# A change to a kernel

A Trainium2 kernel in raw Bass. Each change is traced through the code before it is run; then its result is given, and at the end why.

## The reference

~~~python
import numpy as np
import jax
import jax.numpy as jnp
def _softmax(x, axis=-1):
    return jax.nn.softmax(x, axis=axis)
def _gelu(x):
    return jax.nn.gelu(x, approximate=True)
def _silu(x):
    return jax.nn.silu(x)
def _sigmoid(x):
    return jax.nn.sigmoid(x)
def _layernorm(x, axis=-1, eps=1e-05):
    m = jnp.mean(x, axis=axis, keepdims=True)
    v = jnp.var(x, axis=axis, keepdims=True)
    return (x - m) / jnp.sqrt(v + eps)
def _scatter_add(tgt, idx, src, axis=0):
    return tgt.at[idx].add(src)
def _segment_sum(src, seg, n):
    return jax.ops.segment_sum(src, seg, n)
kernel_name = 'mk_macaron_d1_jaxref_r8_247ae2'
def setup_inputs(seed: int=0):
    np.random.seed(seed)
    _w = jnp.asarray
    def _L0_attn_setup():
        import jax, jax.numpy as jnp
        import numpy as np
        N_HEAD = 16
        def _phi(x):
            return jax.nn.silu(x) + 1.0
        key = jax.random.key(seed)
        ks = jax.random.split(key, 8)
        B, T, D = (8, 512, 128)
        s = 0.02
        return {'x': jax.random.normal(ks[0], (B, T, D), jnp.float32), 'Wq': jax.random.normal(ks[1], (D, D), jnp.float32) * s, 'bq': jax.random.normal(ks[2], (D,), jnp.float32) * s, 'Wk': jax.random.normal(ks[3], (D, D), jnp.float32) * s, 'Wv': jax.random.normal(ks[4], (D, D), jnp.float32) * s, 'bv': jax.random.normal(ks[5], (D,), jnp.float32) * s, 'Wo': jax.random.normal(ks[6], (D, D), jnp.float32) * s, 'bo': jax.random.normal(ks[7], (D,), jnp.float32) * s}
    _L0_attn_in = _L0_attn_setup()
    def _L0_ffn_setup():
        import jax, jax.numpy as jnp
        import numpy as np
        B, S, H = (2, 256, 128)
        E_ROUTED = 8
        TOP_K = 2
        I = 256
        key = jax.random.key(seed)
        ks = jax.random.split(key, 9)
        s = 0.02
        return {'x': jax.random.normal(ks[0], (B, S, H), dtype=jnp.float32), 'shared_gate': jax.random.normal(ks[1], (I, H), dtype=jnp.float32) * s, 'shared_up': jax.random.normal(ks[2], (I, H), dtype=jnp.float32) * s, 'shared_down': jax.random.normal(ks[3], (H, I), dtype=jnp.float32) * s, 'gate_w': jax.random.normal(ks[4], (E_ROUTED, H, I), dtype=jnp.float32) * s, 'up_w': jax.random.normal(ks[5], (E_ROUTED, H, I), dtype=jnp.float32) * s, 'down_w': jax.random.normal(ks[6], (E_ROUTED, I, H), dtype=jnp.float32) * s, 'router_w': jax.random.normal(ks[7], (E_ROUTED, H), dtype=jnp.float32) * s, 'routing_bias': jnp.zeros((E_ROUTED,), dtype=jnp.float32)}
    _L0_ffn_in = _L0_ffn_setup()
    _d = {'L0_attn_x': _L0_attn_in['x'], 'L0_attn_Wq': _L0_attn_in['Wq'], 'L0_attn_bq': _L0_attn_in['bq'], 'L0_attn_Wk': _L0_attn_in['Wk'], 'L0_attn_Wv': _L0_attn_in['Wv'], 'L0_attn_bv': _L0_attn_in['bv'], 'L0_attn_Wo': _L0_attn_in['Wo'], 'L0_attn_bo': _L0_attn_in['bo'], 'L0_ffn_shared_gate': _L0_ffn_in['shared_gate'], 'L0_ffn_shared_up': _L0_ffn_in['shared_up'], 'L0_ffn_shared_down': _L0_ffn_in['shared_down'], 'L0_ffn_gate_w': _L0_ffn_in['gate_w'], 'L0_ffn_up_w': _L0_ffn_in['up_w'], 'L0_ffn_down_w': _L0_ffn_in['down_w'], 'L0_ffn_router_w': _L0_ffn_in['router_w'], 'L0_ffn_routing_bias': _L0_ffn_in['routing_bias']}
    _x0 = _d['L0_attn_x']
    _d['L0_attn_x'] = jax.random.normal(jax.random.fold_in(jax.random.key(seed), 1), (32, 256, 128), dtype=_x0.dtype)
    del _x0
    return _d
def reference(L0_attn_x, L0_attn_Wq, L0_attn_bq, L0_attn_Wk, L0_attn_Wv, L0_attn_bv, L0_attn_Wo, L0_attn_bo, L0_ffn_shared_gate, L0_ffn_shared_up, L0_ffn_shared_down, L0_ffn_gate_w, L0_ffn_up_w, L0_ffn_down_w, L0_ffn_router_w, L0_ffn_routing_bias):
    def _L0_attn_ref(x, Wq, bq, Wk, Wv, bv, Wo, bo):
        import jax, jax.numpy as jnp
        import numpy as np
        N_HEAD = 16
        def _phi(x):
            return jax.nn.silu(x) + 1.0
        B, T, D = x.shape
        H = N_HEAD
        Dh = D // H
        scale = Dh ** (-0.25)
        q = x @ Wq.T + bq
        k = x @ Wk.T
        v = x @ Wv.T + bv
        q = q.reshape(B, T, H, Dh).transpose(0, 2, 1, 3) * scale
        k = k.reshape(B, T, H, Dh).transpose(0, 2, 1, 3) * scale
        v = v.reshape(B, T, H, Dh).transpose(0, 2, 1, 3)
        phi_q = _phi(q)
        phi_k = _phi(k)
        kv = jnp.einsum('bhtd,bhte->bhde', phi_k, v)
        out = jnp.einsum('bhtd,bhde->bhte', phi_q, kv)
        wv = out.transpose(0, 2, 1, 3).reshape(B, T, D)
        return wv @ Wo.T + bo
    def _L0_ffn_ref(x, shared_gate, shared_up, shared_down, gate_w, up_w, down_w, router_w, routing_bias):
        import jax, jax.numpy as jnp
        import numpy as np
        B, S, H = (2, 256, 128)
        E_ROUTED = 8
        TOP_K = 2
        I = 256
        b, s, h = x.shape
        shared = jnp.einsum('bsi,hi->bsh', jax.nn.silu(jnp.einsum('bsh,ih->bsi', x, shared_gate)) * jnp.einsum('bsh,ih->bsi', x, shared_up), shared_down)
        logits = jnp.einsum('bsh,eh->bse', x, router_w) + routing_bias
        probs = jax.nn.sigmoid(logits)
        scores, indices = jax.lax.top_k(probs, TOP_K)
        scores = scores / jnp.sum(scores, axis=-1, keepdims=True)
        t = b * s
        xf = x.reshape(t, h)
        idx = indices.reshape(t, TOP_K)
        sc = scores.reshape(t, TOP_K)
        w = jnp.zeros((t, E_ROUTED), dtype=x.dtype)
        w = w.at[jnp.arange(t)[:, None], idx].add(sc)
        g = jax.nn.silu(jnp.einsum('th,ehi->tei', xf, gate_w))
        u = jnp.einsum('th,ehi->tei', xf, up_w)
        combined = jnp.einsum('tei,eih,te->th', g * u, down_w, w)
        return shared + combined.reshape(b, s, h)
    x = L0_attn_x
    x = x + 0.5 * _L0_ffn_ref(_layernorm(x, axis=-1), L0_ffn_shared_gate, L0_ffn_shared_up, L0_ffn_shared_down, L0_ffn_gate_w, L0_ffn_up_w, L0_ffn_down_w, L0_ffn_router_w, L0_ffn_routing_bias)
    x = x + _L0_attn_ref(_layernorm(x, axis=-1), L0_attn_Wq, L0_attn_bq, L0_attn_Wk, L0_attn_Wv, L0_attn_bv, L0_attn_Wo, L0_attn_bo)
    x = x + 0.5 * _L0_ffn_ref(_layernorm(x, axis=-1), L0_ffn_shared_gate, L0_ffn_shared_up, L0_ffn_shared_down, L0_ffn_gate_w, L0_ffn_up_w, L0_ffn_down_w, L0_ffn_router_w, L0_ffn_routing_bias)
    return x
_drawn_inputs = setup_inputs
def setup_inputs(seed=0):
    import zlib
    import numpy as np
    out = dict(_drawn_inputs(seed))
    spreads = {'L0_ffn_routing_bias': (0.0, 0.8)}
    factors = {'L0_attn_bq': 22.833,
     'L0_attn_bo': 8.0,
     'L0_ffn_shared_gate': 8.0,
     'L0_ffn_shared_up': 8.0,
     'L0_ffn_shared_down': 8.0,
     'L0_ffn_gate_w': 8.0,
     'L0_ffn_up_w': 8.0,
     'L0_ffn_down_w': 8.0,
     'L0_ffn_router_w': 8.0}
    for name, (base, spread) in spreads.items():
        noise = np.random.default_rng([zlib.crc32(name.encode()), seed]).standard_normal(out[name].shape)
        drawn = base * np.exp(spread * noise) if base else spread * noise
        out[name] = jnp.asarray(drawn.astype(out[name].dtype))
    for name, factor in factors.items():
        out[name] = (out[name] * factor).astype(out[name].dtype)
    return out
~~~

## The kernel

This version passes the check below. Parts that the changes do not touch are left out, as marked.

~~~python
from contextlib import ExitStack
import concourse.bass as bass
from concourse import mybir
F32 = mybir.dt.float32
F32R = mybir.dt.float32r
BF16 = mybir.dt.bfloat16
I32 = mybir.dt.int32
ALU = mybir.AluOpType
ACT = mybir.ActivationFunctionType
AX_X = mybir.AxisListType.X
P = 128
SUB = 4
# ... lines 13 to 27 left out
OUT_RING = 12
# ... lines 29 to 90 left out
def wait_count(eng, sem, value):
    if value > 0:
        eng.wait_ge(sem, value)
def macaron(nc, x_in, w_experts, router_wT, routing_bias, w_attn, bq, bv, bo, out):
    tokens = x_in.shape[0]
    tiles = TILES
# ... lines 97 to 105 left out
    y_rows = nc.dram_tensor("y_rows", (nobody + PAD_BLOCKS * ROWS, P), F32, kind="Internal").ap()
    y_tiles = y_rows[0:nobody].rearrange("(n w p s) d -> n p w (s d)", w=PICKS, p=P, s=SUB)
    with ExitStack() as ctx:
        def sb(name, shape, dt=F32):
            return ctx.enter_context(nc.sbuf_tensor(name, shape, dt))
        def bank(name):
            return ctx.enter_context(nc.psum_tensor(name, [P, 512], F32))
        def sem(name):
            return ctx.enter_context(nc.semaphore(name))
        def ring(n, name, shape, dt=F32):
            return [sb(f"{name}{i}", shape, dt) for i in range(n)]
        def sems(n, name):
            return [sem(f"{name}{i}") for i in range(n)]
# ... lines 119 to 122 left out
        w_gu = sb("w_gu", [P, EXPERTS, 2, 2 * INNER], F32R)
        w_dn = sb("w_dn", [P, EXPERTS, HALVES, P])
        slot_gu = two("slot_gu", [P, 2, 2 * INNER], F32R)
        shared_raw = sb("shared_raw", [P, 2 * INNER])
        attn_raw = sb("attn_raw", [P, 4 * P])
        wo = attn_raw[:, 3 * P:4 * P]
        router_raw = sb("router_raw", [P, ROUTED])
        router_parts = sb("router_parts", [P, 2 * ROUTED], F32R)
        router_hi, router_lo = router_parts[:, 0:ROUTED], router_parts[:, ROUTED:2 * ROUTED]
        bias_b = sb("bias_b", [P, ROUTED])
        bq_col = sb("bq_col", [P, 1])
        bq_scaled = sb("bq_scaled", [P, 1])
        bv_b = sb("bv_b", [P, P])
        bo_rows = sb("bo_rows", [2, P])
        bo_hi = sb("bo_hi", [2, P], F32R)
        bo_lo = sb("bo_lo", [2, P])
        bo_first = sb("bo_first", [2, P])
        bo_parts = sb("bo_parts", [2, P], F32R)
        ones_rows = sb("ones_rows", [2, P], F32R)
        ident = sb("ident", [P, P])
        before = sb("before", [P, P], BF16)
        all_ones = sb("all_ones", [P, P], BF16)
        head_mask = sb("head_mask", [P, P])
        ones = sb("ones", [P, P])
        widths = (tiles * PICKS * SUB, ROUTED, cells + 3 * ROUTED, 1, ROUTED, PAD_BLOCKS * JS)
        starts = [sum(widths[:i]) for i in range(len(widths))]
        phi_q = two("phi_q", [P, TT])
        counting_i = phi_q[1][:].bitcast(I32)[:, 0:sum(widths)]
        counting = sb("counting", [P, sum(widths)])
        def part(a, i):
            return a[:, starts[i]:starts[i] + widths[i]]
        region_start, cell_expert, slot_number, falling, nobody_numbers = [part(counting, i) for i in range(1, 6)]
# ... lines 155 to 229 left out
        def result_rows(f, s):
            return send_pairs(f, RESULTS_TILE + s % OUT_RING // 4)[:, JS * (s % 4):JS * (s % 4 + 1), 0:P]
# ... lines 232 to 238 left out
        kvo_sb = sb("kvo_sb", [P, 2, P])
# ... lines 240 to 245 left out
        def proj_bank(t, k):
            return (u_bank if (3 * t + k) % 2 else g_bank)[0 if t == 0 else 1]
        kv_bank, kvo_bank = rank_bank[:, 0:2 * P], rank_bank[:, 2 * P:4 * P]
        att_bank = shared_bank
        ranks_at = [rank_bank[:, 0:(MOST + 1) * ROUTED],
                    route_bank[:, 2 * MOST * ROUTED:(3 * MOST + 1) * ROUTED]]
        x_first, x_some, x_rest = sem("x_first"), sem("x_some"), sem("x_rest")
        router_loaded, attn_loaded, down_loaded = sem("router_loaded"), sem("attn_loaded"), sem("down_loaded")
        w_loaded = sems(2, "w_loaded")
        memsets, consts_ready, counted, pad_ready = sem("memsets"), sem("consts_ready"), sem("counted"), sem("pad_ready")
        counting_ready, cleared, pool_cleared = sem("counting_ready"), sem("cleared"), sem("pool_cleared")
        split_hi, split_lo = sem("split_hi"), sem("split_lo")
        bq_ready, ones_ready, bo_ready = sem("bq_ready"), sem("ones_ready"), sem("bo_ready")
        stats_done, norm_step, rstd_done = sem("stats_done"), sem("norm_step"), sem("rstd_done")
        xn_done, send_xn_done = sem("xn_done"), sem("send_xn_done")
        xT_psum, xT_hi_done, xT_lo_done = sem("xT_psum"), sem("xT_hi_done"), sem("xT_lo_done")
        logits_psum, route_step, score_silu_done = sem("logits_psum"), sem("route_step"), sem("score_silu_done")
        ranks_psum, send_copied, filled_reset = sem("ranks_psum"), sem("send_copied"), sem("filled_reset")
        numbers_ready, row_tail_done = sem("numbers_ready"), sem("row_tail_done")
        cells_ready, tables_loaded = sem("cells_ready"), sem("tables_loaded")
        sent = sems(SEND_RING, "sent")
        table_step, padded, nobody_region = sem("table_step"), sem("padded"), sem("nobody_region")
        gu_psum, silu_done, h_done = sem("gu_psum"), sem("silu_done"), sem("h_done")
        shared_psum, shared_added = sem("shared_psum"), sem("shared_added")
        rows_loaded, slot_gu_done = sems(ROW_RING, "rows_loaded"), sem("slot_gu_done")
        slot_xT_psum, slot_hi_done, slot_lo_done = sem("slot_xT_psum"), sem("slot_hi_done"), sem("slot_lo_done")
        slot_g_psum, slot_u_psum = sem("slot_g_psum"), sem("slot_u_psum")
        slot_silu_done, slot_h_done, slot_y_psum = sem("slot_silu_done"), sem("slot_h_done"), sem("slot_y_psum")
        y_to_done, y_out_done = sem("y_to_done"), sem("y_out_done")
        mixed_w_loaded, mixed_ready = sems(2, "mixed_w_loaded"), sem("mixed_ready")
        y_sent = sems(OUT_RING, "y_sent")
        y_loaded = sems(Y_RING, "y_loaded")
        first_added, both_added = sem("first_added"), sem("both_added")
        proj_psum = sem("proj_psum")
        q_silu_done, k_silu_done, v_done = sem("q_silu_done"), sem("k_silu_done"), sem("v_done")
        phi_q_done, phi_k_done = sem("phi_q_done"), sem("phi_k_done")
        kv_psum, kv_done, kvo_psum, kvo_done = sem("kv_psum"), sem("kv_done"), sem("kvo_psum"), sem("kvo_done")
        att_psum, x_attended = sem("att_psum"), sem("x_attended")
        stored = sem("stored")
# ... lines 285 to 287 left out
        def x_tile(t):
            return x[:, t, :]
# ... lines 290 to 302 left out
        def by_sub(bank_):
            return bank_.rearrange("p (j d) -> p j d", j=SUB)
# ... lines 305 to 367 left out
        def _(sp):
            sp.dma_start(x[:, 0, :].rearrange("p (b n) -> p b n", b=2), x_view[0]).then_inc(x_first, 16)
            sp.dma_start(router_raw[:], router_wT).then_inc(router_loaded, 16)
            sp.dma_start(bias_b[:], routing_bias.partition_broadcast(P)).then_inc(router_loaded, 16)
            sp.dma_start(w_raw[0][:], w_experts[0, :, 0:2 * INNER]).then_inc(w_loaded[0], 16)
            for t in range(1, 4):
                sp.dma_start(x[:, t, :].rearrange("p (b n) -> p b n", b=2), x_view[t]).then_inc(x_some, 16)
            sp.dma_start(w_dn[:].rearrange("p e c n -> p e (c n)"),
                         w_experts[:, :, 2 * INNER:].rearrange("e p n -> p e n")).then_inc(down_loaded, 16)
            for t in range(4, tiles):
                sp.dma_start(x[:, t, :].rearrange("p (b n) -> p b n", b=2), x_view[t]).then_inc(x_rest, 16)
            sp.dma_start(attn_raw[:], w_attn).then_inc(attn_loaded, 16)
            sp.dma_start(shared_raw[:], w_experts[0, :, 0:2 * INNER]).then_inc(attn_loaded, 16)
            sp.dma_start(bq_col[:], bq).then_inc(attn_loaded, 16)
            sp.dma_start(bv_b[:], bv.partition_broadcast(P)).then_inc(attn_loaded, 16)
            sp.dma_start(bo_rows[:], bo.partition_broadcast(2)).then_inc(attn_loaded, 16)
            for e in range(1, EXPERTS):
                wait_count(sp, split_lo, 0 if e == 1 else split_expert(e - 2))
                sp.dma_start(w_raw[e % 2][:], w_experts[e, :, 0:2 * INNER]).then_inc(w_loaded[e % 2], 16)
                if e == 2:
                    sp.wait_ge(pad_ready, 1)
                    sp.dma_start(x_rows[ROUTED * region:].rearrange("(b p j) d -> p b (j d)", p=P, j=JS),
                                 nobody_pad.rearrange("p b j d -> p b (j d)")).then_inc(nobody_region, 16)
            def load_tables(f, first, last):
                sp.wait_ge(table_step, f * TABLE_STEPS + (FIRST_TABLE if first == 0 else TABLE_STEPS))
                for k, table in enumerate((row_table, w_table)):
                    sp.dma_start(table[0:1, first:last], slot_int[first:last, k:k + 1]).then_inc(tables_loaded, 16)
            def load_rows(f, s):
                n = slot_of(f, s)
# ... lines 397 to 417 left out
            def load_picks(f, t):
# ... lines 419 to 421 left out
                for m in range(last - OUT_RING + 1, last + 1):
                    sp.wait_ge(y_sent[m % OUT_RING], y_sent_count(m))
# ... lines 424 to 477 left out
        def _(pool):
# ... lines 479 to 486 left out
            pool.memset(ident[:], 0.0).then_inc(memsets, 1)
            pool.wait_ge(memsets, 1)
            pool.affine_select(out=ident[:], in_=ident[:], compare_op=ALU.not_equal, fill=1.0, base=0,
                               pattern=[[-1, P]], channel_multiplier=1).then_inc(consts_ready, 1)
            pool.memset(head_mask[:], 1.0).then_inc(memsets, 1)
            pool.memset(ones[:], 1.0).then_inc(ones_ready, 1)
# ... lines 493 to 496 left out
            pool.affine_select(out=before[:], in_=before[:], compare_op=ALU.is_ge, fill=0.0, base=-1,
                               pattern=[[1, P]], channel_multiplier=-1).then_inc(consts_ready, 1)
# ... lines 499 to 502 left out
            pool.affine_select(out=heads, in_=heads, compare_op=ALU.is_ge, fill=0.0, base=HEAD - 1,
                               pattern=[[HEAD, HEADS], [0, HEAD]], channel_multiplier=-1).then_inc(consts_ready, 1)
# ... lines 505 to 525 left out
                        pool.indirect_dma_start(
                            x_rows, bass.IndirectOffsetOnAxis(ap=send_to[b % SEND_TO_RING][:, w, k:k + 1], axis=0),
                            send[ring_of(f, t)][:, w, j, :], None).then_inc(sent[ring_of(f, t)], 16)
                        if f == 1 and w * SUB + j + 1 == POWER_AFTER and t + LAG_G < tiles:
                            deviation(t + LAG_G)
            def slot_tile(f, s):
                n = slot_of(f, s)
                k = n % OUT_RING
                pool.wait_ge(y_to_done, n + 1)
                pool.wait_ge(y_out_done, n + 1)
                for j in range(JS):
                    pool.indirect_dma_start(
                        y_rows, bass.IndirectOffsetOnAxis(ap=y_to[k][:, j:j + 1], axis=0),
                        result_rows(f, s)[:, j, :], None).then_inc(y_sent[k], 16)
            for f in range(2):
                for t in range(tiles):
                    ffn_tile(f, t)
                for s in range(slots):
                    slot_tile(f, s)
        @block.scalar
        def _(act):
            def split_high(e):
                act.wait_ge(w_loaded[e % 2], (e // 2 + 1) * 16)
                act.activation(w_gu[:, e, 0, :], w_raw[e % 2][:], ACT.Copy).then_inc(split_hi, 1)
            def high(item):
                kind, f, t = item
                act.wait_ge(xT_psum, TR[item] + 1)
# ... lines 553 to 558 left out
                if item in PLAIN:
                    act.wait_ge(padded, ROUTED * 16)
                    act.activation(plain_xT(item), by_sub(tr_bank[:]), ACT.Copy).then_inc(xT_hi_done, 1)
                else:
                    act.activation(xT_of(item)[0][:], tr_bank[:], ACT.Copy).then_inc(xT_hi_done, 1)
            def normalise(t, subs=range(SUB)):
                item = (ATTN, 1, t)
                if t - 1 in BY_VECTOR:
                    act.wait_ge(xn_done, t)
                act.wait_ge(norm_step, normalised_after(item))
                wait_count(act, xT_psum, TR[(ATTN, 1, t - 2)] + 1 if t > 1 else 0)
                for j in subs:
                    bias, scale = norm_of(item, j)
                    last = act.activation(xn[t % 2][:, j, :], x_sub(t, j), ACT.Identity, bias=bias, scale=scale)
                    if j == SUB - 1:
                        last.then_inc(xn_done, 1)
# ... lines 575 to 578 left out
            def send_normalised(f, t):
# ... lines 580 to 582 left out
                if f == 1 and t == (RESULTS_TILE - tiles) % SEND_RING:
                    for m in range(slots - OUT_RING, slots):
                        act.wait_ge(y_sent[m % OUT_RING], y_sent_count(m))
# ... lines 586 to 590 left out
            def send_second(f, t):
                k = ring_of(f, t)
                act.wait_ge(send_xn_done, f * tiles + t + 1)
                act.activation(send[k][:, 1, :, 0:P], send[k][:, 0, :, 0:P], ACT.Copy).then_inc(send_copied, 1)
# ... lines 595 to 605 left out
            def dispatch():
# ... lines 607 to 640 left out
                for b in range(WRITTEN_OUT, len(BATCHES[f])):
# ... lines 642 to 644 left out
                        high((FFN, f, ahead[0]))
                    for c in range(HALVES):
                        silu(f * tiles + ts[0], c)
                    route_silu(f, b)
                    if len(ahead) > 1:
                        high((FFN, f, ahead[1]))
                    if len(ts) > 1:
                        for c in range(HALVES):
                            silu(f * tiles + ts[1], c)
                    for t in ts:
                        if 1 <= t < EXPERTS:
                            split_high(t)
                        if t == tiles - 3:
                            act.wait_ge(attn_loaded, 80)
                            act.activation(bo_hi[:], bo_rows[:], ACT.Copy).then_inc(bo_ready, 1)
                            act.wait_ge(ones_ready, 1)
                            act.activation(ones_rows[:], ones[0:2, :], ACT.Copy).then_inc(bo_ready, 1)
                    if b + 2 < len(BATCHES[f]):
                        normalise_batch(f, b + 2)
            def slot_weights(f, s):
                n = slot_of(f, s)
                if s in (0, FIRST_SLOTS):
                    act.wait_ge(tables_loaded, tables_count(f, s))
                i = entry(s)
                e = act.value_load(w_table[0:1, i:i + 1], min_val=1, max_val=ROUTED)
                wait_count(act, slot_u_psum, n - 1)
                act.activation(slot_gu[n % 2][:].rearrange("p a n -> p (a n)"),
                               w_gu[:, bass.ds(e, 1)].rearrange("p e a n -> p (e a n)").bitcast(F32),
                               ACT.Copy).then_inc(slot_gu_done, 1)
            def slot_high(f, s):
# ... lines 675 to 677 left out
                act.activation(xT_hi[n % 2][:, 0:ROWS], slot_tr[n % 2][:, 0:ROWS], ACT.Copy).then_inc(slot_hi_done, 1)
            def mixed_copy(f, s):
# ... lines 680 to 684 left out
                act.activation(mixed_xT, slot_tr[n % 2][:, 0:ROWS], ACT.Copy).then_inc(slot_hi_done, 1)
# ... lines 686 to 722 left out
            def k_plus(t):
                act.wait_ge(k_silu_done, 2 * t + 2)
                k_all = phi_k[t % 2].rearrange("p s d -> p (s d)")
                act.activation(k_all, k_all, ACT.Identity, bias=ones[:, 0:1]).then_inc(phi_k_done, 1)
            def q_silu(t):
                act.wait_ge(proj_psum, 3 * t + 3)
                wait_count(act, att_psum, t - 1)
                if t == 0:
                    act.wait_ge(bq_ready, 1)
                act.activation(phi_q[t % 2][:], proj_bank(t, 2)[:], ACT.Silu, bias=bq_scaled[:, 0:1],
                               scale=SCALE).then_inc(q_silu_done, 1)
            def q_plus(t):
                act.wait_ge(q_silu_done, t + 1)
                act.activation(phi_q[t % 2][:], phi_q[t % 2][:], ACT.Identity, bias=ones[:, 0:1]).then_inc(phi_q_done, 1)
            def kvo_out(t):
                act.wait_ge(kvo_psum, t + 1)
                wait_count(act, att_psum, t)
                act.activation(kvo_sb[:].rearrange("p b d -> p (b d)"), kvo_bank, ACT.Copy).then_inc(kvo_done, 1)
# ... lines 741 to 768 left out
            act.wait_ge(ones_ready, 1)
            act.activation(first_silu[:], ones[:, 0:1], ACT.Silu)
            act.wait_ge(router_loaded, 32)
            act.activation(router_hi, router_raw[:], ACT.Copy).then_inc(split_hi, 1)
# ... lines 773 to 777 left out
        def _(pe):
# ... lines 779 to 782 left out
            def warm_up():
                for k in range(WARM_UP):
                    pe.matmul(tr_bank[:, (k % SUB) * P:(k % SUB + 1) * P], ident[:], ident[:], start=True, stop=True)
            def transpose_x(item):
                kind, f, t = item
                if kind == ATTN:
                    pe.wait_ge(xn_done, t + 1)
# ... lines 790 to 797 left out
                for j in range(SUB):
                    last = pe.transpose(tr_bank[:, j * P:(j + 1) * P], rows_[:, j, :], ident[:])
# ... lines 800 to 821 left out
            def ranks(f, b):
# ... lines 823 to 827 left out
                for j in range(n):
                    last = pe.matmul(out_ap[:, (j + 1) * ROUTED:].rearrange("p (s e) -> p s e", e=ROUTED), all_ones[:],
                                     mask_[:, j, :].unsqueeze(1).to_broadcast([P, n - j, ROUTED]),
                                     start=False, stop=(j == n - 1))
                last.then_inc(ranks_psum, 1)
            def gate_up(n, c, par):
# ... lines 834 to 838 left out
                if (FFN, 1, n - tiles) in PLAIN:
                    xs = plain_xT((FFN, 1, n - tiles))
                    pe.matmul(by_sub(g_bank[k][:]), shared_raw[:, c * P:(c + 1) * P], xs, start=True, stop=True)
                    pe.matmul(by_sub(u_bank[k][:]), shared_raw[:, INNER + c * P:INNER + (c + 1) * P], xs, start=True, stop=True
# ... lines 843 to 866 left out
            def dispatch():
# ... lines 868 to 872 left out
                pe.wait_ge(consts_ready, 2)
# ... lines 874 to 911 left out
            def slot_transpose(f, s):
# ... lines 913 to 916 left out
                for j in range(JS):
                    last = pe.transpose(slot_tr[n % 2][:, j * P:(j + 1) * P], rows[f][n % ROW_RING][:, j, 0:P], ident[:])
# ... lines 919 to 964 left out
            def slot_stage(f):
# ... lines 966 to 980 left out
                if f == 0:
                    pe.wait_ge(attn_loaded, 80)
# ... lines 983 to 1001 left out
            def query(t):
                pe.wait_ge(v_done, 2 * t + 1)
                pe.matmul(by_sub(proj_bank(t, 2)[:]), attn_raw[:, 0:P], plain_xT((ATTN, 1, t)), start=True, stop=True
# ... lines 1005 to 1012 left out
                                         phi_k[t % 2][:, 2 * b + j, :], start=(j == 0), stop=(j == 1))
                last.then_inc(kv_psum, 1)
            def times_wo(t):
                pe.wait_ge(kv_done, t + 1)
                for b in range(2):
                    last = pe.matmul(kvo_bank[:, b * P:(b + 1) * P], kv_sb[:, b, :], wo, start=True, stop=True)
                last.then_inc(kvo_psum, 1)
            def attend(t):
                pe.wait_ge(kvo_done, t + 1)
                pe.wait_ge(phi_q_done, t + 1)
                wait_count(pe, x_attended, t)
                pe.wait_ge(shared_added, tiles + max(0, t - LAG_G - 1))
                if t == 0:
                    pe.wait_ge(bo_ready, 5)
                pe.matmul(att_bank[:].rearrange("p (j d) -> p j d", j=SUB), ones_rows[:],
                          bo_parts[:].unsqueeze(1).to_broadcast([2, SUB, P]), start=True, stop=False)
                for j in range(SUB):
                    last = pe.matmul(att_bank[:, j * P:(j + 1) * P], phi_q[t % 2][:, j * P:(j + 1) * P],
                                     kvo_sb[:, j // 2, :], start=False, stop=(j == SUB - 1))
                last.then_inc(att_psum, 1)
            def middle():
                for i in range(TURNS.stop):
                    attn, proj, g, tr = 0 <= i < tiles, 0 <= i + 1 < tiles, 0 <= i - LAG_G < tiles, 0 <= i - LAG_T < tiles
                    if i == 0:
                        pe.wait_ge(y_out_done, slots)
                    if attn:
                        key_value(i)
                    if i + 2 < tiles:
                        transpose_x((ATTN, 1, i + 2))
                    if proj:
                        project(i + 1, 0)
                    if g:
# ... lines 1045 to 1063 left out
            pe.wait_ge(consts_ready, 1)
# ... lines 1065 to 1070 left out
        def _(dve):
# ... lines 1072 to 1092 left out
            def normaliser(q, first, last):
# ... lines 1094 to 1100 left out
                for step in range(first, last):
# ... lines 1102 to 1112 left out
                    if step == 4:
                        op = dve.scalar_tensor_tensor(out=yy, in0=yy, scalar=CUBIC, in1=yy, op0=ALU.subtract, op1=ALU.mult)
# ... lines 1115 to 1144 left out
            def low(item):
                hi, lo = xT_of(item)
                dve.wait_ge(xT_hi_done, TR[item] + 1)
                dve.tensor_tensor(lo[:], tr_bank[:], hi[:].bitcast(F32), ALU.subtract).then_inc(xT_lo_done, 1)
# ... lines 1149 to 1153 left out
            def add_shared(f, t):
                dve.wait_ge(shared_psum, f * tiles + t + 1)
                dve.scalar_tensor_tensor(out=x_tile(t), in0=shared_bank[:], scalar=0.5, in1=x_tile(t), op0=ALU.mult,
                                         op1=ALU.add).then_inc(shared_added, 1)
            def split_low(e):
                dve.wait_ge(split_hi, split_expert(e))
                dve.tensor_tensor(w_gu[:, e, 1, :], w_raw[e % 2][:], w_gu[:, e, 0, :].bitcast(F32),
                                  ALU.subtract).then_inc(split_lo, 1)
            def route(f, b, first, last):
# ... lines 1163 to 1173 left out
                def wide(a):
                    return a[:, 0:n].unsqueeze(2).to_broadcast(one)
                def by_expert(a):
                    return a.unsqueeze(1).to_broadcast(one)
# ... lines 1178 to 1180 left out
                for step in range(first, last):
# ... lines 1182 to 1228 left out
                    if step == 20:
                        op = dve.tensor_tensor(pick_place[:, :, 0:n, :], pick[:, :, 0:n, :],
                                               grid(place).unsqueeze(1).to_broadcast(both), ALU.mult)
# ... lines 1232 to 1242 left out
                    if step == 25:
                        op = dve.scalar_tensor_tensor(
                            out=number_weight[:, :, ts[0] * SUB:ts[0] * SUB + n, 1], in0=picks(prob), scalar=0.5,
                            in1=inv_total[:, 0:n].unsqueeze(1).to_broadcast([P, PICKS, n]), op0=ALU.mult, op1=ALU.mult)
# ... lines 1247 to 1253 left out
            def mixed_constants():
                for k in range(9):
# ... lines 1256 to 1264 left out
                    if k == 3:
                        op = dve.tensor_scalar(half_pair[:], slot_number, FULL_SLOTS + 0.5, None, ALU.subtract)
                    if k == 4:
                        op = dve.tensor_scalar(half_pair[:], half_pair[:], 0.5, ROUND, ALU.mult, ALU.add)
                    if k == 5:
                        op = dve.tensor_scalar(half_pair[:], half_pair[:], ROUND, None, ALU.subtract)
# ... lines 1271 to 1273 left out
                    if k == 7:
                        op = dve.tensor_scalar(second_rows[:], second_rows[:], float(FULL_SLOTS), float(P), ALU.subtract, ALU.mult)
                    if k == 8:
                        op = dve.scalar_tensor_tensor(out=split_place[:], in0=half_pair[:], scalar=float(FIRST_SLOTS),
                                                      in1=slot_number, op0=ALU.add, op1=ALU.subtract)
# ... lines 1279 to 1281 left out
            def first_table(f, first, last):
# ... lines 1283 to 1286 left out
                for k in range(first, last):
# ... lines 1288 to 1291 left out
                    if k == 0:
                        op = dve.scalar_tensor_tensor(out=by_cell(blocks[:, 0:width]), in0=filled[:, 0:nb + 1, :],
                                                      scalar=0.5 * (ROWS - 1),
                                                      in1=region_start.unsqueeze(1).to_broadcast([P, nb + 1, ROUTED]),
                                                      op0=ALU.add, op1=ALU.subtract)
                    if k == 1:
                        op = dve.scalar_tensor_tensor(out=blocks[:, width:more], in0=filled[:, nb, :], scalar=0.5 * (ROWS - 1),
                                                      in1=region_start, op0=ALU.subtract, op1=ALU.subtract)
                    if k == 2:
                        op = dve.tensor_scalar(blocks[:, 0:more], blocks[:, 0:more], 1.0 / ROWS, ROUND, ALU.mult, ALU.add)
                    if k == 3:
                        op = dve.tensor_scalar(blocks[:, 0:more], blocks[:, 0:more], ROUND, None, ALU.subtract)
                    if k == 4:
                        op = dve.tensor_tensor(by_cell(blocks[:, 0:width]), by_cell(blocks[:, 0:width]),
                                               blocks[:, width:more].unsqueeze(1).to_broadcast([P, nb + 1, ROUTED]), ALU.min)
# ... lines 1307 to 1316 left out
                    if k == 9:
                        op = dve.tensor_tensor(in_cell[:, 0:n_cells], passed[:, 0:n_cells], passed[:, 1:n_cells + 1],
                                               ALU.subtract)
                    if k == 10:
                        op = dve.tensor_tensor(partly[:, ROUTED:width], blocks[:, ROUTED:width], opened[:, ROUTED:width],
                                               ALU.subtract)
                    if k == 11:
                        op = dve.scalar_tensor_tensor(out=by_cell(cell_value[:, 0, 0:n_cells]), in0=by_cell(partly[:, ROUTED:width]),
                                                      scalar=float(ROWS),
                                                      in1=region_start.unsqueeze(1).to_broadcast([P, nb, ROUTED]),
                                                      op0=ALU.mult, op1=ALU.add)
                    if k == 12:
                        op = dve.tensor_tensor(slot_value[:, :, 0:n_cells], cell_value[:, :, 0:n_cells],
                                               in_cell[:, 0:n_cells].unsqueeze(1).to_broadcast([P, 2, n_cells]), ALU.mult)
# ... lines 1331 to 1341 left out
                    if k == 17:
                        op = dve.tensor_tensor(in_cell[:, 0:n_cells], partly[:, ROUTED:width], partly[:, ROUTED - 1:width - 1],
                                               ALU.subtract)
# ... lines 1345 to 1347 left out
            def whole_table(f, first, last):
# ... lines 1349 to 1355 left out
                for k in range(first, last):
# ... lines 1357 to 1361 left out
                    if k == 1:
                        op = dve.scalar_tensor_tensor(out=by_cell(blocks[:, 0:width]), in0=filled[:, 0:nb + 1, :],
                                                      scalar=0.5 * (ROWS - 1),
                                                      in1=region_start.unsqueeze(1).to_broadcast([P, nb + 1, ROUTED]),
                                                      op0=ALU.add, op1=ALU.subtract)
                    if k == 2:
                        op = dve.scalar_tensor_tensor(out=blocks[:, width:more], in0=filled[:, nb, :], scalar=0.5 * (ROWS - 1) - P,
                                                      in1=region_start, op0=ALU.add, op1=ALU.subtract)
                    if k == 3:
                        op = dve.tensor_scalar(blocks[:, 0:more], blocks[:, 0:more], 1.0 / ROWS, ROUND, ALU.mult, ALU.add)
                    if k == 4:
                        op = dve.tensor_scalar(blocks[:, 0:more], blocks[:, 0:more], ROUND, None, ALU.subtract)
                    if k == 5:
                        op = dve.tensor_reduce(pair_count[:], blocks[:, width:more], AX_X, ALU.add)
                    if k == 6:
                        op = dve.tensor_scalar(split_pairs[:], pair_count[:], float(FULL_SLOTS), 0.0, ALU.subtract, ALU.max)
                    if k == 7:
                        op = dve.tensor_tensor(single[:, 0, ROUTED:], totals, blocks[:, width:more], ALU.subtract)
# ... lines 1380 to 1383 left out
                    if k == 11:
                        op = dve.scalar_tensor_tensor(out=for_half[:], in0=split_pairs[:].to_broadcast([P, ROUTED]), scalar=2.0,
# ... lines 1386 to 1389 left out
                    if k == 13:
                        op = dve.tensor_tensor(limit[:], totals, for_half[:], ALU.subtract)
                    if k == 14:
                        op = dve.tensor_copy(blocks[:, width:more], totals)
                    if k == 15:
                        op = dve.tensor_tensor(by_cell(blocks[:, 0:width]), by_cell(blocks[:, 0:width]),
                                               limit[:].unsqueeze(1).to_broadcast([P, nb + 1, ROUTED]), ALU.min)
                    if k == 16:
                        op = dve.tensor_tensor(by_cell(blocks[:, 0:width]), by_cell(blocks[:, 0:width]),
                                               taken[:].unsqueeze(1).to_broadcast([P, nb + 1, ROUTED]), ALU.max)
# ... lines 1400 to 1408 left out
                    if k == 21:
                        op = dve.scalar_tensor_tensor(out=gap[:], in0=split_pairs[:], scalar=float(FULL_SLOTS),
                                                      in1=opened[:, width - 1:width], op0=ALU.add, op1=ALU.subtract)
# ... lines 1412 to 1431 left out
                    if k == 29:
                        op = dve.tensor_scalar(passed[:, n_cells + 1:singles + 1], gap_end[:].to_broadcast([P, ROUTED]),
# ... lines 1434 to 1437 left out
                    if k == 31:
                        op = dve.tensor_tensor(in_cell[:, 0:end + 1], passed[:, 0:end + 1], passed[:, 1:end + 2], ALU.subtract)
                    if k == 32:
                        op = dve.tensor_tensor(partly[:, ROUTED:more], blocks[:, ROUTED:more], opened[:, ROUTED:more], ALU.subtract)
                    if k == 33:
                        op = dve.scalar_tensor_tensor(out=by_cell(cell_value[:, 0, 0:n_cells]), in0=by_cell(partly[:, ROUTED:width]),
                                                      scalar=float(ROWS),
                                                      in1=region_start.unsqueeze(1).to_broadcast([P, nb, ROUTED]),
# ... lines 1446 to 1452 left out
                    if k == 36:
                        op = dve.tensor_tensor(slot_value[:, :, 0:end + 1], cell_value[:, :, 0:end + 1],
                                               in_cell[:, 0:end + 1].unsqueeze(1).to_broadcast([P, 2, end + 1]), ALU.mult)
# ... lines 1456 to 1470 left out
            def add_pick(f, t, w):
# ... lines 1472 to 1476 left out
                dve.tensor_tensor(x_tile(t), y_in[t % Y_RING][:, w, :], x_tile(t), ALU.add).then_inc((first_added, both_added)[w], 1)
# ... lines 1478 to 1480 left out
            def dispatch():
# ... lines 1482 to 1513 left out
                for b in range(WRITTEN_OUT, len(BATCHES[f])):
# ... lines 1515 to 1533 left out
                        norm(NORM_OF[(FFN, f, BATCHES[f][b + 2][0])][0])
                    if b > 0:
                        add_shared(f, ts[0] - 1)
                    if len(ts) > 1:
                        multiply_tile(f, ts[1])
                        add_shared(f, ts[0])
                    if not ahead:
                        table_piece(f, "last tile")
                        table_piece(f, "dispatched")
                    for t in ts:
                        if 1 <= t < EXPERTS:
                            split_low(t)
                        if t == tiles - 3:
                            dve.wait_ge(bo_ready, 2)
                            dve.tensor_tensor(bo_lo[:], bo_rows[:], bo_hi[:].bitcast(F32), ALU.subtract).then_inc(bo_ready, 1)
                            dve.wait_ge(consts_ready, 1)
                            dve.tensor_scalar(bo_first[:], bo_hi[:].bitcast(F32), ident[0:2, 0:1], None, ALU.mult).then_inc(bo_ready, 1)
                            dve.wait_ge(bo_ready, 4)
                            dve.scalar_tensor_tensor(out=bo_parts[:], in0=bo_lo[:], scalar=ident[0:2, 1:2], in1=bo_first[:],
                                                     op0=ALU.mult, op1=ALU.add).then_inc(bo_ready, 1)
                            dve.tensor_scalar(bq_scaled[:], bq_col[:], SCALE, None, ALU.mult).then_inc(bq_ready, 1)
            def slot_low(f, s):
                n = slot_of(f, s)
                if mixed(n):
                    return
                dve.wait_ge(slot_hi_done, n + 1)
                dve.tensor_tensor(xT_lo[n % 2][:, 0:ROWS], slot_tr[n % 2][:, 0:ROWS],
                                  xT_hi[n % 2][:, 0:ROWS].bitcast(F32), ALU.subtract).then_inc(slot_lo_done, 1)
            def slot_multiply(f, s):
                n = slot_of(f, s)
                par = n % 2
                dve.wait_ge(slot_silu_done, n + 1)
                dve.wait_ge(slot_u_psum, n + 1)
                wait_count(dve, slot_y_psum, n - 1)
                dve.tensor_tensor(h[par][0][:], silu_g[par][:], u_bank[par][:], ALU.mult).then_inc(slot_h_done, 1)
            def slot_results(f, s):
# ... lines 1570 to 1572 left out
                wait_count(dve, y_sent[k], y_sent_count(n - OUT_RING))
# ... lines 1574 to 1577 left out
                dve.tensor_tensor(result_rows(f, s), y_bank[n % 2][:, 0:ROWS].rearrange("p (j d) -> p j d", j=JS),
                                  row[:, :, WEIGHT:WEIGHT + 1].to_broadcast([P, JS, P]), ALU.mult).then_inc(y_out_done, 1)
# ... lines 1580 to 1613 left out
            def value(t, h_):
# ... lines 1615 to 1617 left out
                dve.tensor_tensor(v_sb[t % 2][:, 2 * h_:2 * h_ + 2, :],
                                  proj_bank(t, h_)[:].rearrange("p (j n) -> p j n", j=2)[:, :, P:2 * P],
                                  bv_b[:].unsqueeze(1).to_broadcast([P, 2, P]), ALU.add).then_inc(v_done, 1)
            def normalise_rows(t):
                item = (ATTN, 1, t)
                dve.wait_ge(norm_step, normalised_after(item))
                dve.wait_ge(xn_done, t)
                dve.wait_ge(xT_psum, TR[(ATTN, 1, t - 2)] + 1)
                for j in range(SUB):
                    bias, scale = norm_of(item, j)
                    last = dve.tensor_scalar(xn[t % 2][:, j, :], x_sub(t, j), scale, bias, ALU.mult, ALU.add)
                last.then_inc(xn_done, 1)
            def mask_heads(t):
                dve.wait_ge(kv_psum, t + 1)
                wait_count(dve, kvo_psum, t)
                dve.tensor_tensor(kv_sb[:], kv_bank.rearrange("p (b d) -> p b d", b=2),
                                  head_mask[:].unsqueeze(1).to_broadcast([P, 2, P]), ALU.mult).then_inc(kv_done, 1)
            def add_attention(t):
                dve.wait_ge(att_psum, t + 1)
                dve.tensor_tensor(x_tile(t), att_bank[:], x_tile(t), ALU.add).then_inc(x_attended, 1)
            x_waits = {0: (x_first, 16), 1: (x_some, 48), 4: (x_rest, 16 * (tiles - 4))}
            for mask_ in mask.values():
                last_set = dve.memset(mask_[:], 0.0)
            last_set.then_inc(cleared, 1)
            def constants():
                dve.wait_ge(counted, 6)
                dve.tensor_copy(counting[:], counting_i).then_inc(counting_ready, 1)
                dve.wait_ge(counting_ready, 1)
                dve.wait_ge(cleared, 1)
                dve.tensor_copy(number_weight[:, :, :, 0], part(counting, 0).rearrange("p (w n) -> p w n", w=PICKS)
                                ).then_inc(numbers_ready, 1)
                dve.tensor_copy(filled[:, 0, :], region_start).then_inc(filled_reset, 1)
                dve.wait_ge(split_hi, SPLIT_ROUTER)
                dve.tensor_tensor(router_lo, router_raw[:], router_hi.bitcast(F32),
                                  ALU.subtract).then_inc(split_lo, 1)
            def padding_constants():
                dve.wait_ge(pool_cleared, 5)
                unused = nobody_numbers.rearrange("p (b j) -> p b j", j=JS)
                dve.tensor_copy(nobody_pad[:, :, :, NUMBER], unused[:, ROUTED:])
                dve.tensor_copy(pad[:, :, :, NUMBER], unused[:, 0:ROUTED]).then_inc(pad_ready, 1)
                dve.memset(passed[:, 0:1], 1.0).then_inc(cells_ready, 1)
                dve.tensor_copy(cell_value[:, 1, :], cell_expert[:, 0:cells + 2 * ROUTED + 1]).then_inc(cells_ready, 1)
            def middle():
                for i in TURNS:
                    attn, proj, g, tr = 0 <= i < tiles, 0 <= i + 1 < tiles, 0 <= i - LAG_G < tiles, 0 <= i - LAG_T < tiles
                    late = [t for t in LATE_TURN if LATE_TURN[t] == i]
                    if attn:
                        mask_heads(i)
                    if 0 < i + 1 < tiles:
                        value(i + 1, 0)
                    for t in late:
                        add_pick(0, t, 0)
                    if g:
                        route(1, i - LAG_G, RECIP_STEP, ROUTE_STEPS)
                        row_tails(1, i - LAG_G)
                        if i - LAG_G == tiles - 1:
                            whole_table(1, 0, 1)
                        multiply(tiles + i - LAG_G, 0)
                        if i - LAG_G == tiles - 1:
                            table_piece(1, "last tile")
# ... lines 1678 to 1709 left out
            dve.wait_ge(consts_ready, 3)
# ... lines 1711 to 1717 left out
def kernel(**inputs):
# ... lines 1719 to 1725 left out
    arrays = {
# ... lines 1727 to 1733 left out
        "bo": a["L0_attn_bo"],
# ... lines 1735 to 1742 left out
~~~

## The check

Each version is built for the chip and then run in the instruction-level simulator with its race detector on. The run must end, and the outputs must be finite and agree with the reference within bounds. A version can fail by a data race, a semaphore race, a deadlock, NaN or inf, wrong values, a read of memory that it has not written, or a refusal by the build. The simulator fills memory that was never written with NaN and refuses most reads of bytes that still belong to an earlier tile.

## Change 1, to the kernel above

~~~diff
--- before.py
+++ after.py
@@ -536,7 +536,7 @@
                 for j in range(JS):
                     pool.indirect_dma_start(
                         y_rows, bass.IndirectOffsetOnAxis(ap=y_to[k][:, j:j + 1], axis=0),
-                        result_rows(f, s)[:, j, :], None).then_inc(y_sent[k], 16)
+                        result_rows(f, s)[:, j, :], None, compute_op=ALU.add).then_inc(y_sent[k], 16)
             for f in range(2):
                 for t in range(tiles):
                     ffn_tile(f, t)
~~~

### Trace

1. The diff has one hunk, in `slot_tile(f, s)` on the gpsimd queue. The indirect scatter from `result_rows(f, s)[:, j, :]` into `y_rows` gains `compute_op=ALU.add`. It touches the DRAM tensor `y_rows`, the SBUF result ring, the index tile `y_to[k][:, j:j + 1]` and the semaphore `y_sent[k]`. Shapes, indices and increments (16 per DMA) stay as they were.

2. Is the operation legal where it is issued? The Trainium skill's DMA page says that per-element accumulation during a DMA belongs to the software path issued from GpSimd. This DMA is on `pool`. `y_rows` is declared `F32`, and `y_out_done` is raised by a vector multiply into `result_rows(f, s)`. The declaration of that view's backing tensor is left out, but the diff does not change the source. The printed lines give no cause for a refusal.

3. Do the counts change? For n = 0, k = 0: the waits are `y_to_done` >= 1 and `y_out_done` >= 1, then JS scatters add 16 each to `y_sent[0]`. For n = OUT_RING = 12, k is 0 again, and the vector side waits `y_sent[k]` at `y_sent_count(n - OUT_RING)` before it reuses the ring entry. The last slot, n = 2 * slots - 1, has the same form. The number of increments is unchanged in each trip, so no wait is starved and no semaphore gains a setter.

4. The access itself changes. A plain scatter only wrote its destination. Now each element is formed as old `y_rows` value plus result, so every named row is read before it is written. The DMA page describes an accumulate in this way: it reads its destination and writes it later. The question is who writes those bytes before the first trip.

5. The declaration is `y_rows = nc.dram_tensor("y_rows", (nobody + PAD_BLOCKS * ROWS, P), F32, kind="Internal").ap()`. It is neither an input nor an initialised tensor. The printed uses are this scatter and the view `y_tiles`, from which `load_picks` must read after its `y_sent` waits. The printed fill of a nobody region goes to another tensor: `sp.dma_start(x_rows[ROUTED * region:]...)`, from `nobody_pad`. The pool memsets shown write `ident`, `head_mask` and `ones`, all in SBUF. A clear of `y_rows` in an omitted line is not shown; the plain scatter needed none, as it overwrites each picked row.

6. First trip, f = 0, s = 0, j = 0: up to 128 rows named by `y_to[0][:, 0:1]` are read. Each holds the NaN fill. NaN plus a finite result is NaN, and it is written back. A middle slot meets rows no earlier slot has named, since each (pick, token) has its own row in `y_tiles`; those rows are NaN too. After the last slot of f = 0 every picked row is NaN.

7. Does NaN reach the output? `load_picks` brings rows into `y_in`, and `add_pick` does `dve.tensor_tensor(x_tile(t), y_in[t % Y_RING][:, w, :], x_tile(t), ALU.add)`. If the run went on, `x` would become NaN in all 128 features of each token, and the next layernorm, attention and second feed-forward would all start from it. No mask lies between. Nothing removes the NaN.

8. Suppose the rows had begun at zero. With f = 1 the same picked rows are named again, and the old f = 0 result would be added to the new one. That would be finite wrong values, a second fault, but it is met long after the first.

9. Could a race come first? The accumulate adds a read of the rows it writes. Within f = 0 the picked rows of different slots are distinct, so an unordered sibling scatter does not share them. Between f = 0 and f = 1 the table and row addresses depend on `x` updated from `y_loaded` data after all the `y_sent` waits, which orders the phases. Duplicate use of padding rows depends on table lines left out, so no race is established there.

10. Weighing: the uninitialised destination is certain on every schedule and is met at the first scatter. The underlying cause is a read of unwritten DRAM, but it occurs inside a DMA accumulate and its values are the NaN fill, so the expected report is NaN in the data or output; a report as an unwritten read is the nearest alternative. The stale sum in f = 1 ranks behind. The forecast is a failure by NaN.

Verdict before the run: it produces NaN or inf (chance of passing: 3 in 100).

### Result

The version produced NaN or inf.

~~~text
NonfiniteError: y_rows has 131072 nan elements, 100%
~~~

## Trying a fix

Steps 5 to 7 found it: `y_rows` is never initialised. The 131072 NaN elements equal one tile of `y_tiles`, PICKS 2 x P 128 x SUB 4 x 128. A repair that keeps the accumulate onto these same rows must zero them before each phase's scatters; step 8's stale sum needs the second clear.

~~~diff
--- before.py
+++ after.py
@@ -283,4 +283,5 @@
         att_psum, x_attended = sem("att_psum"), sem("x_attended")
         stored = sem("stored")
+        y_cleared = sem("y_cleared")
         SPLIT_ROUTER = 1
         def split_expert(e):
@@ -541,4 +542,15 @@
                 for t in range(tiles):
                     ffn_tile(f, t)
+                pool.wait_ge(consts_ready, 1)
+                wait_count(pool, first_added, f * tiles)
+                wait_count(pool, both_added, f * tiles)
+                y_clear = y_rows.rearrange("(r p) (c d) -> (p c) r d", p=P // 4, c=2)
+                clear_starts = range(0, y_clear.shape[1], 64)
+                for r in clear_starts:
+                    r_end = min(r + 64, y_clear.shape[1])
+                    pool.dma_start(y_clear[:, r:r_end, :],
+                                   ident[P // 2:P, 0:P // 2].unsqueeze(1).to_broadcast([P // 2, r_end - r, P // 2])
+                                   ).then_inc(y_cleared, 16)
+                pool.wait_ge(y_cleared, (f + 1) * 16 * len(clear_starts))
                 for s in range(slots):
                     slot_tile(f, s)
~~~

The lower left quarter of `ident` is zero, so both phases add onto zeros. In f = 1 the waits on `first_added` and `both_added` put the clear after every f = 0 pick is used, and the dispatch just issued already needed those picks. No SBUF is taken, one semaphore is. The risks are a refusal of the broadcast source or view, and slots that repeat a padding row, where accumulates could race. A pass is likely. Chance of passing: 77 in 100.

The patched version passed the check.

The run confirms that zeroed rows let the accumulating scatters give right values; the patched version was not run on a chip. It cures the fault. That PICKS is 2, and that the dispatch already needed the f = 0 picks, rest on left-out lines. No run tested the second clear or the two added-pick waits alone. Given up is overlap: `pool` holds its first scatter until the whole clear lands.

## Why change 1 failed

The deciding rule is on the Trainium skill's DMA page: an accumulate reads its destination and writes it later. The NaN fill is the checker's own. Before the change the plain scatter only wrote the picked rows, so their earlier content did not matter, in the first phase or in the second.

A chip would be harmed too (not run). Row numbers come from `part(counting, 0)`, whose width `tiles * PICKS * SUB` covers one feed-forward, so both use the same rows. Even from zeroed DRAM, f = 1 would add onto the f = 0 results.

The trace in hindsight. The forecast was right. Steps 4 to 6 decided it, and they hold.

The result settles the doubt left in step 5: no omitted line cleared those rows, since a whole region was NaN. It also settles step 2, as the build accepted the operation. The patched version keeps the accumulate and clears the rows before each phase, so step 8's stale sum does not arise in it; no run showed that fault alone.

Left-out lines carried the order of the `load_picks` read in step 5, the last slot number `2 * slots - 1` in step 3, and the ordering between phases and the padding rows in step 9. The pass of the patched version, which still accumulates, shows no race on the padding rows under this check.

To carry over. When a scatter DMA changes from overwrite to accumulate, check who initialises every destination row before the first one, and whether a later pass names the same rows again without a clear.
